# A change to a kernel

A Trainium2 kernel in Tile. Each change is traced through the code before it is run; then its result is given, and at the end why.

## The inputs

From the reference program:

~~~python
kernel_name = 'mk_conv_attn_hybrid_d2_conv_nchw256_1e4387'
~~~

The reference program's inputs, by name, type and shape:

~~~text
x: float32 [4, 256, 64, 64]
L0_conv_w_off: float32 [27, 256, 3, 3]
L0_conv_b_off: float32 [27]
L0_conv_w_conv: float32 [256, 256, 3, 3]
L1_attn_gamma: float32 [256]
L1_attn_beta: float32 [256]
L1_attn_Wq: float32 [256, 256]
L1_attn_Wk: float32 [256, 256]
L1_attn_Wv: float32 [256, 256]
L1_attn_Wg: float32 [256, 256]
L1_attn_bg: float32 [256]
L1_attn_Wo: float32 [256, 256]
L1_attn_bo: float32 [256]
L1_ffn_router_w: float32 [8, 256]
L1_ffn_w1: float32 [8, 256, 256]
L1_ffn_b1: float32 [8, 256]
L1_ffn_w2: float32 [8, 256, 256]
L1_ffn_b2: float32 [8, 256]
~~~

## The kernel

This version passes the check below. Parts that the changes do not touch are left out, as marked.

~~~python
import math
from contextlib import ExitStack
import concourse.bass as bass
import concourse.tile as tile
from concourse import mybir
from concourse.masks import make_identity
from concourse._compat import with_exitstack
F32 = mybir.dt.float32
I32 = mybir.dt.int32
AF = mybir.ActivationFunctionType
ALU = mybir.AluOpType
AX = mybir.AxisListType
PSUM = bass.MemoryType.PSUM
DRAM = bass.MemoryType.DRAM
P = 128
B, C, H, W = 4, 256, 64, 64
HW = H * W
NCH = C // P
K2 = 9
NR = HW // P
NOFF = 3 * K2
QUAD = 32
# ... lines 23 to 29 stand in the diff
STEPS = NR * K2
NGB = 10
AHEAD = NGB + 1
LOAD_AHEAD = 6
FIRST = 32
EARLY = 3
PERIOD = 22
NBLK = HW // BLK
GROUP = 8
EPS = 1e-5
HALVES = 2
HB = NBLK // HALVES
TOK = B * HB * BLK
# ... lines 43 to 50 left out
NG = B * NT
ROW = C + 4
ATT_SCALE = 1.0 / math.sqrt(DHEAD) / math.sqrt(HW)
@with_exitstack
def conv_attn_moe_kernel(
# ... lines 56 to 70 left out
    router_w: bass.AP,
# ... lines 72 to 75 left out
    out: bass.AP,
):
    nc = tc.nc
    V, S, T, G = nc.vector, nc.scalar, nc.tensor, nc.gpsimd
    const = ctx.enter_context(tc.tile_pool(name="const", bufs=1))
    dram = ctx.enter_context(tc.tile_pool(name="dram", bufs=1, space=DRAM))
    ident = const.tile([P, P], F32, name="ident")
# ... lines 83 to 89 stand in the diff
        mv = m.rearrange("p (g s) -> p g s", s=size)
        G.memset(m, value)
        G.affine_select(
            out=mv, in_=mv, compare_op=ALU.is_ge, fill=0.0, base=0,
            pattern=[[-size, P // size], [0, size]], channel_multiplier=1,
        )
        G.affine_select(
            out=mv, in_=mv, compare_op=ALU.is_ge, fill=0.0, base=size - 1,
            pattern=[[size, P // size], [0, size]], channel_multiplier=-1,
        )
        return m
    def per_channel(ap, name):
        t = const.tile([P, NCH], F32, name=name)
        with nc.allow_non_contiguous_dma(reason="a small vector, one element per partition"):
            nc.sync.dma_start(t, ap.rearrange("(ch p) -> p ch", p=P))
        return t
    def load_weight(pool, ap, name):
# ... lines 107 to 114 stand in the diff
                T.transpose(tp[:, ch * P : (ch + 1) * P], w[:, ch * P : (ch + 1) * P], ident)
            wT = pool.tile([P, C], F32, name=f"{name}_wT{n}", tag="sT")
            S.copy(wT, tp)
            for ch in range(NCH):
                T.matmul(
                    pr[:, n, :], wT[:, ch * P : (ch + 1) * P], rw[:, ch, :],
                    start=(ch == 0), stop=(ch == NCH - 1),
                )
# ... lines 123 to 144 stand in the diff
        st = pool.tile([P, NT, V.BN_STATS_DIM], F32, name=f"{name}_st", tag="ln_st")
        mv = pool.tile([P, NT, V.BN_AGGR_DIM], F32, name=f"{name}_mv", tag="ln_mv")
        for i in range(NT):
            V.bn_stats(st[:, i, :], src[:, i, :])
            V.bn_aggr(mv[:, i, :], st[:, i, :])
        r = rstd_of(pool, mv[:, :, 1], NT, name, twice)
        for i in range(NT):
            V.tensor_scalar(
                dst[:, i, :], src[:, i, :], mv[:, i, 0:1], r[:, i : i + 1],
                ALU.subtract, ALU.mult,
            )
    tables = [dram.tile([TH * TW, 2 * C], F32, name=f"table{b}") for b in range(B)]
    t1 = [
        [dram.tile([P, NT, CR], F32, name=f"t1_{b}_{j}") for j in range(NBLK)]
        for b in range(B)
    ]
    with ExitStack() as actx:
        aw = actx.enter_context(tc.tile_pool(name="a_w", bufs=1))
# ... lines 163 to 165 left out
        atmp = actx.enter_context(tc.tile_pool(name="a_tmp", bufs=1))
        ag = actx.enter_context(tc.tile_pool(name="a_gather", bufs=1))
        asm = actx.enter_context(tc.tile_pool(name="a_sm", bufs=5))
        ast = actx.enter_context(tc.tile_pool(name="a_stage", bufs=2))
        ps_tp = actx.enter_context(tc.tile_pool(name="ps_tp", bufs=4, space=PSUM))
        ps_om = actx.enter_context(tc.tile_pool(name="ps_om", bufs=2, space=PSUM))
        ps_acc = actx.enter_context(tc.tile_pool(name="ps_acc", bufs=2, space=PSUM))
        group_mean = block_diagonal(aw, "group_mean", GROUP, 1.0 / GROUP)
        xraw = {}
        def load_image(b):
            t = ax.tile([P, NCH, HW], F32, name=f"xraw{b}", tag="xraw")
            for ch in range(NCH):
                for h in range(2):
                    cols = slice(h * HW // 2, (h + 1) * HW // 2)
# ... lines 180 to 185 left out
        woff_sb = aw.tile([P, NCH, 3, 3, QUAD], F32, name="woff_sb")
        V.memset(woff_sb, 0.0)
        for ch in range(NCH):
# ... lines 189 to 192 left out
        boff_sb = aw.tile([3 * QUAD, 1], F32, name="boff_sb")
        V.memset(boff_sb, 0.0)
        nc.sync.dma_start(boff_sb[QUAD : QUAD + NOFF], b_off.unsqueeze(1))
        tap_sum = aw.tile([3 * QUAD, NOFF], F32, name="tap_sum")
        for kj in range(3):
            ps = slice(kj * QUAD, (kj + 1) * QUAD)
            V.tensor_copy(tap_sum[ps], ident[ps, kj * QUAD : kj * QUAD + NOFF])
        ocs = [aw.tile([3 * QUAD, RB, W], F32, name=f"oc{n}") for n in range(3)]
        for oc in ocs:
            V.memset(oc, 0.0)
# ... lines 203 to 209 stand in the diff
            tv = tables[b].rearrange("(y x) (two c) -> y x two c", x=TW, two=2)
            zv = zeros.rearrange("p (a two c) -> p a two c", a=1, two=2)
            nc.sync.dma_start(tv[0, 1 : W + 1, 0, :], zeros[:W, :C])
            nc.sync.dma_start(tv[H, 1 : W + 1, 1, :], zeros[:W, :C])
            nc.sync.dma_start(tv[H + 1], zv[:TW, 0])
            nc.sync.dma_start(tv[: H + 1, 0], zv[: H + 1, 0])
            nc.sync.dma_start(
                tv[: H + 1, W + 1 :], zv[: H + 1].to_broadcast([H + 1, 2, 2, C])
            )
        grid = aw.tile([P, 2, NR, K2], F32, name="grid")
        taps = aw.tile([P, 2, NR, K2], F32, name="taps")
        gi = atmp.tile([P, 2, NR, K2], I32, name="gi", tag="ki32")
        for half in range(2):
            ps = slice(half * 64, half * 64 + 64)
            G.iota(gi[ps, 0], pattern=[[2, NR], [0, K2]], base=half - 1, channel_multiplier=0)
            G.iota(gi[ps, 1], pattern=[[0, NR], [0, K2]], base=-1, channel_multiplier=1)
        V.tensor_copy(grid, gi)
        ti = atmp.tile([P, 2, NR, K2], I32, name="ti", tag="ki32")
        G.iota(ti[:, 0], pattern=[[0, NR], [1, 3], [0, 3]], base=0, channel_multiplier=0)
        G.iota(ti[:, 1], pattern=[[0, NR], [0, 3], [1, 3]], base=0, channel_multiplier=0)
        V.tensor_copy(taps, ti)
        params, stores = {}, {}
        def pieces(b):
            first, later = [], []
            xr = xraw[b]
            st = asm.tile([P, NCH, NBLK, V.BN_STATS_DIM], F32, name=f"gst{b}", tag="gst", bufs=1)
            mv = asm.tile([P, NCH, V.BN_AGGR_DIM], F32, name=f"gmv{b}", tag="gmv", bufs=2)
            gm = asm.tile([P, NCH], F32, name=f"gm{b}", tag="gm", bufs=2)
            dv = asm.tile([P, NCH], F32, name=f"dv{b}", tag="dv", bufs=2)
            nb = asm.tile([P, NCH], F32, name=f"nb{b}", tag="nb", bufs=2)
# ... lines 240 to 242 left out
            def stats(ch, j):
                V.bn_stats(st[:, ch, j, :], xr[:, ch, j * BLK : (j + 1) * BLK])
                if j == NBLK - 1:
                    V.bn_aggr(mv[:, ch, :], st[:, ch].rearrange("p j s -> p (j s)"))
            def group_of(src):
                pm.append(ps_om.tile([P, NCH], F32, name=f"pm{b}_{len(pm)}", tag="om"))
                T.matmul(pm[-1], group_mean, src, start=True, stop=True)
            def deviations():
                V.tensor_copy(gm, pm[0])
                V.tensor_tensor(dv, mv[:, :, 0], gm, ALU.subtract)
                V.tensor_tensor(dv, dv, dv, ALU.mult)
                V.tensor_tensor(dv, dv, mv[:, :, 1], ALU.add)
            def shift():
                V.scalar_tensor_tensor(nb, gm, -1.0, rs, ALU.mult, ALU.mult)
            n = FIRST
            out_ = later if b else first
            for ch in range(NCH):
                for j in range(NBLK):
                    out_.append((n, lambda ch=ch, j=j: stats(ch, j)))
                    n += 1
            out_.append((n + 1, lambda: group_of(mv[:, :, 0])))
            out_.append((n + 2, deviations))
            out_.append((n + 3, lambda: group_of(dv)))
            out_.append((n + 4, lambda: V.tensor_scalar(ve, pm[1], EPS, None, ALU.add)))
            out_.append(
                (n + 5, lambda: G.tensor_tensor(rs, ve, nhalf[:, :NCH], ALU.pow))
            )
            out_.append((n + 7, shift))
# ... lines 271 to 273 left out
            om = atmp.tile([P, NR, NOFF], F32, name=f"om{b}", tag="om") if b else None
            def block(q, at, table=True, offsets=True, alone=False):
# ... lines 276 to 280 left out
                def norm(ch):
                    if ch == 0:
# ... lines 283 to 286 left out
                        if lo > y0:
                            G.memset(t["xs"][:, :, 0, :], 0.0)
                        if hi < y0 + RB + 2:
                            G.memset(t["xs"][:, :, RB + 1, :], 0.0)
                    to, of = t["xs"][:, ch, lo - y0 : hi - y0], xrv[:, ch, lo:hi]
                    scale, bias = rs[:, ch : ch + 1], nb[:, ch : ch + 1]
                    if alone:
                        V.tensor_scalar(to, of, scale, bias, ALU.mult, ALU.add)
                    else:
                        S.activation(to, of, AF.Identity, bias=bias, scale=scale)
# ... lines 297 to 304 left out
                def leave(i):
# ... lines 306 to 308 left out
                    S.copy(zt[:, i, :], t["tp"])
# ... lines 310 to 320 left out
                def rows_of(n):
                    if n == 0:
                        t["po"] = ps_om.tile([3 * QUAD, RB, W], F32, name=f"po{b}_{q}", tag="om")
# ... lines 324 to 330 left out
                def shifted(kj):
                    ps = slice(kj * QUAD, (kj + 1) * QUAD)
                    to = slice(max(0, 1 - kj), W - max(0, kj - 1))
                    of = slice(max(0, kj - 1), W - max(0, 1 - kj))
                    S.activation(
                        oc[ps, :, to], t["po"][ps, :, of], AF.Identity, bias=boff_sb[ps]
                    )
                def summed(half):
                    if half == 0:
                        t["pt"] = ps_om.tile([P, NT, NOFF], F32, name=f"pt{b}_{q}", tag="om")
                    ocf = oc.rearrange("p y x -> p (y x)")
                    for i in range(half * 2, half * 2 + 2):
# ... lines 343 to 346 left out
                def kept():
                    of[q] = om[:, rows_in(q), :] if b else atmp.tile(
                        [P, NT, NOFF], F32, name=f"om{b}_{q}", tag="om_", bufs=2
# ... lines 350 to 369 left out
            def positions(rows, given, at, each):
# ... lines 371 to 382 left out
                def placed():
                    V.tensor_tensor(
                        tmp("pos", "pos"),
                        given()[:, :, : 2 * K2].rearrange("p r (k two) -> p two r k", two=2),
                        grid[:, :, rows], ALU.add,
                    )
# ... lines 389 to 401 left out
                def add(a, c):
# ... lines 403 to 409 left out
                def other():
# ... lines 411 to 452 left out
            for q in range(EARLY, NBLK):
                at = (q - 2) * NT * K2 + 12
# ... lines 455 to 463 left out
        ss, tps, sTs, accs, outs, last_corner = {}, {}, {}, {}, {}, {}
# ... lines 465 to 479 left out
        def corner0(n):
            b, r, k = split(n)
            ss[n] = asm.tile([P, C], F32, name=f"s{n}", tag="s")
# ... lines 483 to 486 left out
        def corner(n, c):
            if 0 <= n < B * STEPS:
                b, r, k = split(n)
                last_corner[n] = V.scalar_tensor_tensor(
                    ss[n], gs[n % NGB][:, c * C : (c + 1) * C],
                    params[b][1][:, c, r, k : k + 1], ss[n], ALU.mult, ALU.add,
# ... lines 493 to 497 left out
        def turned(n):
            s = ss.pop(n)
# ... lines 500 to 504 left out
        def to_sbuf(n):
            sTs[n] = asm.tile([P, C], F32, name=f"sT{n}", tag="sT")
            S.copy(sTs[n], tps.pop(n))
        def product(n):
            b, r, k = split(n)
            if k == 0:
                accs[n // K2] = ps_acc.tile([P, BLK], F32, name=f"acc{b}_{r}", tag="acc")
# ... lines 512 to 517 left out
                for ch in range(NCH):
                    T.matmul(
                        accs[n // K2][:, C:CR], xraw[b][:, ch, r * P : (r + 1) * P],
                        rwc_sb[:, ch, :], start=False, stop=False,
                    )
            sT = sTs.pop(n)
            for ch in range(NCH):
                T.matmul(
                    accs[n // K2][:, :CR], sT[:, ch * P : (ch + 1) * P], wconv_sb[:, ch, k, :],
                    start=False, stop=(k == K2 - 1 and ch == NCH - 1),
                )
        def done(tile_):
            b, r = divmod(tile_, NR)
            if r % NT == 0:
                outs[b] = ast.tile([P, NT, CR], F32, name=f"o{b}_{r}", tag="o")
            S.copy(outs[b][:, r % NT, :], accs.pop(tile_)[:, :CR])
            if r % NT == NT - 1:
                nc.sync.dma_start(t1[b][r // NT], outs[b])
        borders(0)
        todo = {}
        for when, fn in pieces(0):
            todo.setdefault(when, []).append(fn)
        routed(
            [wconv_sb[:, ch, k, :] for k in range(K2) for ch in range(NCH)], rwc_sb, ps_tp, ps_om,
# ... lines 542 to 544 left out
        with tc.manual_schedule(engines=order):
# ... lines 546 to 552 left out
            for n in range(total + 2):
                b, at = divmod(n + LOAD_AHEAD, STEPS)
                if at == 0 or n == 0:
                    if b + 1 < B:
# ... lines 557 to 559 left out
                        for when, fn in pieces(b + 1):
                            todo.setdefault(b * STEPS + when, []).append(fn)
# ... lines 562 to 572 left out
                for fn in todo.pop(n, ()):
                    fn()
                if n % 2 == 0 and n + NGB < total:
                    g = gather(n + NGB)
                    tc.add_manual_dep(
# ... lines 578 to 581 left out
                        reason="the next gather's buffer",
# ... lines 583 to 585 left out
    STATE = BLK * C // P
    early_state = state_pool.tile([P, HB * B * STATE], F32, name="early_state")
    state = [
        [
            early_state[:, (j * B + b) * STATE : (j * B + b + 1) * STATE] if j < HB
            else state_pool.tile([P, STATE], F32, name=f"st{b}_{j}")
# ... lines 592 to 595 left out
    t2 = {
        (b, j): dram.tile([P, NT, C], F32, name=f"t2_{b}_{j}")
        for b in range(B) for j in range(HB)
# ... lines 599 to 601 left out
    def token_major(b, j):
        return state[b][j].rearrange("p (t c) -> p t c", c=C)
    def transpose_in(psum_pool, src, name):
        for ch in range(NCH):
            tp = psum_pool.tile([P, BLK], F32, name=f"{name}_{ch}", tag="tp")
# ... lines 607 to 613 left out
    def project(psum_pool, w, src, ch, name):
        ps = psum_pool.tile([P, BLK], F32, name=name, tag="mm")
        for ci in range(NCH):
            T.matmul(
                ps, w[:, ci, ch * P : (ch + 1) * P], src[:, ci, :],
                start=(ci == 0), stop=(ci == NCH - 1),
            )
        return ps
    route_pool = ctx.enter_context(tc.tile_pool(name="route", bufs=1))
    wctx = ctx.enter_context(ExitStack())
# ... lines 624 to 630 stand in the diff
    nc.sync.dma_start(bo_sb[:, :C], bo.partition_broadcast(P))
    bo_c = per_channel(bo, "bo_c")
    rsum = route_pool.tile([P, NE], F32, name="rsum")
    gamma_c = per_channel(gamma, "gamma_c")
    beta_c = per_channel(beta, "beta_c")
    bg_c = per_channel(bg, "bg_c")
    with ExitStack() as bctx:
        bw = bctx.enter_context(tc.tile_pool(name="b_w", bufs=1))
        bt = bctx.enter_context(tc.tile_pool(name="b_t", bufs=3))
        bs = bctx.enter_context(tc.tile_pool(name="b_s", bufs=2))
        bqk = bctx.enter_context(tc.tile_pool(name="b_qk", bufs=2 * B + 3))
        ps_tp = bctx.enter_context(tc.tile_pool(name="ps_tpb", bufs=3, space=PSUM))
        ps_mm = bctx.enter_context(tc.tile_pool(name="ps_mmb", bufs=4, space=PSUM))
        wq_sb = load_weight(bw, wq, "wq_sb")
        wk_sb = load_weight(bw, wk, "wk_sb")
        with ExitStack() as ectx:
            et = ectx.enter_context(tc.tile_pool(name="e_t", bufs=1))
            ps_e = ectx.enter_context(tc.tile_pool(name="ps_e", bufs=1, space=PSUM))
# ... lines 649 to 655 stand in the diff
                        pb[:, n, :], alike[:, ch, :] if n == 0 else ones, rw_sb[:, ch, :],
# ... lines 657 to 672 stand in the diff
                        mn[:, ch, :], tp, AF.Identity,
                        scale=gamma_c[:, ch : ch + 1], bias=beta_c[:, ch : ch + 1],
                    )
                q = bqk.tile([P, NCH, BLK], F32, name=f"q{b}_{j}", tag="qk")
                k = bqk.tile([P, NCH, BLK], F32, name=f"k{b}_{j}", tag="qk")
                for w, dst, n in ((wq_sb, q, "q"), (wk_sb, k, "k")):
                    for ch in range(NCH):
                        S.copy(dst[:, ch, :], project(ps_mm, w, mn, ch, f"p{n}{b}_{j}_{ch}"))
                qs.append(q)
                ks.append(k)
            for s_ in range(B):
                for t_ in range(B):
                    for ch in range(NCH):
                        junk = bs.tile([P, BLK], F32, name=f"junk{s_}{t_}{ch}_{j}", tag="junk")
                        V.scalar_tensor_tensor(
                            junk, qs[s_][:, ch, :], 1.0, ks[t_][:, ch, :],
# ... lines 689 to 694 stand in the diff
        T.matmul(pl, head_sum, per_ch.rearrange("p ch n -> p (ch n)"), start=True, stop=True)
        rows = NCH * B
        lg = bw.tile([P, rows, B], F32, name="lg")
        V.tensor_scalar(lg, pl.rearrange("p (r t) -> p r t", t=B), ATT_SCALE, None, ALU.mult)
        mx = bw.tile([P, rows], F32, name="mx")
        V.tensor_reduce(mx, lg, AX.X, ALU.max)
        V.tensor_tensor(
            lg, lg, mx.unsqueeze(2).to_broadcast([P, rows, B]), ALU.subtract
        )
        S.activation(lg, lg, AF.Exp)
        V.tensor_reduce(mx, lg, AX.X, ALU.add)
        V.reciprocal(mx, mx)
        V.tensor_tensor(
            att.rearrange("p ch s t -> p (ch s) t"), lg,
            mx.unsqueeze(2).to_broadcast([P, rows, B]), ALU.mult,
        )
    xs_rows = [dram.tile([NE * CAP + TB, ROW], F32, name=f"xs_rows{g}") for g in range(HALVES)]
    ys_rows = [dram.tile([2 * TOK, C], F32, name=f"ys_rows{g}") for g in range(HALVES)]
    gates = route_pool.tile([P, NBLK, 2, NG], F32, name="gates")
    rank_i = route_pool.tile([P, NE], I32, name="rank_i")
    G.iota(rank_i, pattern=[[-1, NE]], base=NE, channel_multiplier=0)
# ... lines 716 to 718 left out
    G.iota(base0_i, pattern=[[CAP, NE]], base=0, channel_multiplier=0)
# ... lines 720 to 722 left out
    G.memset(earlier, 1.0)
    G.affine_select(
# ... lines 725 to 729 left out
    same_expert = route_pool.tile([P, NE, NG], F32, name="same_expert")
    G.memset(same_expert, 1.0)
    G.memset(same_expert[:, :, 0:1], 0.0)
    place_i = route_pool.tile([P, NT], I32, name="place_i")
    G.iota(place_i, pattern=[[1, NT]], base=0, channel_multiplier=NT)
    place = route_pool.tile([P, NT, ROW - C], F32, name="place")
    G.memset(place, 0.0)
    V.tensor_copy(place[:, :, 0], place_i)
    plan_pool = ctx.enter_context(tc.tile_pool(name="plan", bufs=1, side="right"))
    no_row = plan_pool.tile([P, ROW], F32, name="no_row")
    G.memset(no_row, 0.0)
    G.memset(no_row[:, C : C + 1], float(TOK))
    def over_experts(ap):
        return ap.unsqueeze(2).to_broadcast([P, NG, NE])
    def over_tiles(ap):
        return ap.unsqueeze(1).to_broadcast([P, NG, NE])
    def first_max(pool, lg, name, which):
        m = pool.tile([P, NG], F32, name=f"m{which}_{name}", tag=f"top_m{which}")
        V.tensor_reduce(m, lg, AX.X, ALU.max)
        oh = pool.tile([P, NG, NE], F32, name=f"oh{which}_{name}", tag=f"top_oh{which}", bufs=1)
        V.tensor_tensor(oh, lg, over_experts(m), ALU.is_equal)
        V.tensor_tensor(oh, oh, over_tiles(rank), ALU.mult)
        mr = pool.tile([P, NG], F32, name=f"mr{which}_{name}", tag=f"top_mr{which}")
# ... lines 753 to 755 left out
    bu = ctx.enter_context(tc.tile_pool(name="d_u", bufs=B + 2, side="right"))
    bs = ctx.enter_context(tc.tile_pool(name="d_s", bufs=2, side="right"))
    ps_s = ctx.enter_context(tc.tile_pool(name="ps_sd", bufs=1, space=PSUM))
    with ExitStack() as bctx:
        bt = bctx.enter_context(tc.tile_pool(name="d_t", bufs=2))
        ps_mm = bctx.enter_context(tc.tile_pool(name="ps_mmd", bufs=3, space=PSUM))
        ps_o = bctx.enter_context(tc.tile_pool(name="ps_od", bufs=2, space=PSUM))
        ts, gs, os_, pvs, pos_, lns, us, ss, bases = {}, {}, {}, {}, {}, {}, {}, {}, {}
        def value(j, t_, ch):
            if t_ == 0 and ch == 0:
                for s_ in range(B):
                    os_[j, s_] = bt.tile(
                        [P, NCH, BLK], F32, name=f"mix{s_}_{j}", tag="o", bufs=B
                    )
            pv = pvs[j, t_, ch] = project(
                ps_mm, wv_sb, channel_major(t_, j), ch, f"pv{t_}_{j}_{ch}"
            )
            if t_ == 0:
                for s_ in range(B):
                    S.activation(
                        os_[j, s_][:, ch, :], pv, AF.Copy, scale=att[:, ch, s_, 0:1]
                    )
        def mixed(j, t_, ch, images=range(B)):
            for s_ in images:
                o, a = os_[j, s_][:, ch, :], att[:, ch, s_, t_ : t_ + 1]
                V.scalar_tensor_tensor(o, pvs[j, t_, ch], a, o, ALU.mult, ALU.add)
        def gate(j, b):
            g = gs[j, b] = bt.tile([P, NCH, BLK], F32, name=f"gate{b}_{j}", tag="g")
            for ch in range(NCH):
                S.activation(
                    g[:, ch, :],
                    project(ps_mm, wg_sb, channel_major(b, j), ch, f"pg{b}_{j}_{ch}"),
                    AF.Sigmoid, bias=bg_c[:, ch : ch + 1],
                )
        def residual(j, b):
            for i in range(0, NT, 2):
                t = ts[j, b, i] = bt.tile(
# ... lines 793 to 799 stand in the diff
                V.tensor_tensor(o[:, ch, :], o[:, ch, :], g[:, ch, :], ALU.mult)
        def output(j, b):
            o = os_.pop((j, b))
            for i in range(0, NT, 2):
                po = ps_o.tile([P, 2, BLK], F32, name=f"po{b}_{j}_{i}", tag="po")
                pos_[j, b, i] = po
                for n in range(2):
                    for ch in range(NCH):
                        T.matmul(
                            po[:, n, :CR], o[:, ch, (i + n) * P : (i + n + 1) * P],
                            wo_sb[:, ch, :], start=(ch == 0), stop=(ch == NCH - 1),
                        )
# ... lines 812 to 818 stand in the diff
            for i in range(0, NT, 2):
                po, t = pos_.pop((j, b, i)), ts.pop((j, b, i))
                V.tensor_tensor(r[:, i : i + 2, :], po[:, :, :C], t[:, :, :C], ALU.add)
                n = b * NT + i
                V.tensor_tensor(
                    ss[j][:, n : n + 2, :], po[:, :, C:CR], t[:, :, C:], ALU.add
# ... lines 825 to 852 stand in the diff
            for i in range(NT):
                n = b * NT + i
                S.activation(
                    u[:, i, :C], x_[:, i, :], AF.Identity,
                    bias=nb[:, n : n + 1], scale=r[:, n : n + 1],
# ... lines 858 to 865 stand in the diff
            V.tensor_tensor(lg, lg, mean, ALU.add)
            m1, oh1, mr1 = first_max(bs, lg, f"{j}", 1)
            V.scalar_tensor_tensor(lg, oh1, -3.0e38, lg, ALU.mult, ALU.add)
            m2, oh2, _ = first_max(bs, lg, f"{j}", 2)
            dl = bs.tile([P, NG], F32, name=f"dl{j}", tag="dl")
            V.tensor_tensor(dl, m1, m2, ALU.subtract)
            S.activation(gates[:, j, 0], dl, AF.Sigmoid)
            S.activation(gates[:, j, 1], dl, AF.Sigmoid, scale=-1.0)
            for b in range(B):
                S.copy(us[j, b][:, :, C + 1], mr1[:, b * NT : (b + 1) * NT])
            c = bs.tile([P, NE, NG], F32, name=f"c{j}", tag="c", bufs=1)
            V.tensor_tensor(c.rearrange("p e n -> p n e"), oh1, oh2, ALU.add)
            upto = bs.tile([P, NE, NG], F32, name=f"upto{j}", tag="upto", bufs=1)
            V.tensor_tensor_scan(
                upto.rearrange("p e n -> p (e n)"),
                same_expert.rearrange("p e n -> p (e n)"),
                c.rearrange("p e n -> p (e n)"), 0.0, ALU.mult, ALU.add,
            )
            picked[j] = c, upto, oh1, oh2
        def count(j):
            c, upto, oh1, oh2 = picked[j]
            pp = ps_s.tile([P, NE * NG + NE], F32, name=f"pp{j}", tag="small")
            of_tiles = pp[:, : NE * NG]
            T.matmul(of_tiles, ones, upto.rearrange("p e n -> p (e n)"), start=True, stop=False)
            T.matmul(
                of_tiles, not_earlier, c.rearrange("p e n -> p (e n)"), start=False, stop=True
            )
            T.matmul(pp[:, NE * NG :], ones, upto[:, :, NG - 1], start=True, stop=True)
            picked[j] = pp, oh1, oh2
        waiting = []
        scattered = []
        def placed(j):
            pp, oh1, oh2 = picked.pop(j)
            base = bases[j - 1] if j % HB else base0
            pos = bs.tile([P, NG, NE], F32, name=f"pos{j}", tag="lg", bufs=1)
            V.tensor_tensor(
                pos, pp[:, : NE * NG].rearrange("p (e n) -> p n e", n=NG), over_tiles(base),
                ALU.add,
            )
            after = bs.tile([P, NE], F32, name=f"base{j}", tag="base")
            V.tensor_tensor(after, pp[:, NE * NG :], base, ALU.add)
            bases[j] = after
            slots = bs.tile([P, 2, NG], I32, name=f"slots{j}", tag="slots")
            for k, oh in enumerate((oh1, oh2)):
                V.tensor_tensor(oh, oh, pos, ALU.mult)
                row = bs.tile([P, NG], F32, name=f"row{j}_{k}", tag="row")
                V.tensor_reduce(row, oh, AX.X, ALU.add)
                V.tensor_copy(slots[:, k], row)
            waiting.extend(
                (us[j, n // NT], slots, n, k, xs_rows[j // HB])
                for n in range(NG) for k in range(2)
            )
        def scatter(most):
            for _ in range(min(most, len(waiting))):
                u, slots, n, k, rows_ = waiting.pop(0)
                s = G.indirect_dma_start(
                    out=rows_,
                    out_offset=bass.IndirectOffsetOnAxis(ap=slots[:, k, n : n + 1], axis=0),
                    in_=u[:, n % NT, :], in_offset=None,
                )
                in_turn(s, issued[-1:])
                scattered.append(s)
                tc.declare_no_dep(s.ins, group="scatter", reason="disjoint rows")
                tc.add_to_no_dep_group("scatter", s.ins)
        def block(j):
            last = j > 0
# ... lines 932 to 959 stand in the diff
                mixed(j, 3, 1, [b])
                gated(j, b)
            output(j, 0)
            gate(j, 2)
            for ch in range(NCH):
# ... lines 965 to 993 stand in the diff
            base = bases[(g + 1) * HB - 1]
            ends = plan_pool.tile([P, NE], I32, name=f"ends{g}")
            V.tensor_copy(ends, base)
            nt = bs.tile([P, NE], I32, name=f"nt{g}", tag="nt", bufs=1)
            V.tensor_tensor(base, base, base0, ALU.subtract)
            V.tensor_scalar(base, base, float(TB - 1), None, ALU.add)
            V.tensor_copy(nt, base)
            V.tensor_single_scalar(nt, nt, TB.bit_length() - 1, ALU.arith_shift_right)
            ntf = bs.tile([P, NE], F32, name=f"ntf{g}", tag="ntf", bufs=1)
            V.tensor_copy(ntf, nt)
            yield
            cum = bs.tile([P, NE], F32, name=f"cum{g}", tag="cum", bufs=1)
            V.tensor_copy(cum[:, 0:1], ntf[:, 0:1])
            for e in range(1, NE):
                V.tensor_tensor(
                    cum[:, e : e + 1], cum[:, e - 1 : e], ntf[:, e : e + 1], ALU.add
                )
            yield
            past = bs.tile([P, NTILE, NE], F32, name=f"past{g}", tag="past", bufs=1)
            V.tensor_tensor(
                past, tile_f.unsqueeze(2).to_broadcast([P, NTILE, NE]),
                cum.unsqueeze(1).to_broadcast([P, NTILE, NE]), ALU.is_ge,
            )
            ef = bs.tile([P, NTILE], F32, name=f"ef{g}", tag="ef", bufs=1)
            V.tensor_reduce(ef, past, AX.X, ALU.add)
            yield
            V.tensor_tensor(
                past, past, ntf.unsqueeze(1).to_broadcast([P, NTILE, NE]), ALU.mult
            )
            off = bs.tile([P, NTILE], F32, name=f"off{g}", tag="off", bufs=1)
            V.tensor_reduce(off, past, AX.X, ALU.add)
            yield
            V.tensor_tensor(off, tile_f, off, ALU.subtract)
            V.tensor_scalar(off, off, float(TB), None, ALU.mult)
            V.scalar_tensor_tensor(off, ef, float(CAP), off, ALU.mult, ALU.add)
            V.tensor_scalar(off, off, float(NE * CAP), None, ALU.min)
            V.tensor_scalar(ef, ef, float(NE - 1), None, ALU.min)
# ... lines 1031 to 1036 left out
            V.tensor_scalar(tile_rank, ef, -1.0, float(NE), ALU.mult, ALU.add)
            plans[g] = ends, tile_row, tile_e, tile_rank
        def fill(g):
            for e in range(-1, NE):
# ... lines 1041 to 1045 left out
                s = nc.sync.dma_start(
                    xs_rows[g][bass.ds(end, TB)].rearrange("(p t) c -> p t c", p=P),
                    no_row.unsqueeze(1).to_broadcast([P, NTB, ROW]),
                )
                tc.declare_no_dep(s.ins, group="scatter", reason="disjoint rows")
                tc.add_to_no_dep_group("scatter", s.ins)
                yield
        tile_i = bs.tile([P, NTILE], I32, name="tile_i", tag="ef", bufs=1)
        G.iota(tile_i, pattern=[[1, NTILE]], base=0, channel_multiplier=0)
# ... lines 1055 to 1057 left out
        def experts_in():
            b1_sb = bs.tile([P, NCH, NE], F32, name="b1_sb", tag="b1", bufs=1)
            nc.sync.dma_start(b1_sb, b1.rearrange("(ch p) e -> p ch e", p=P))
            for e in range(NE):
                for w, at in ((w1, 0), (w2, W1ROW)):
                    nc.sync.dma_start(
                        experts[:, e, at : at + NCH * C].rearrange(
# ... lines 1065 to 1076 left out
        for j in range(NBLK):
            block(j)
            if j == HB:
# ... lines 1080 to 1083 left out
            if j == HB + 1:
# ... lines 1085 to 1094 left out
    def fetch(n):
        g, q = tiles[n]
        row = nc.sync.value_load(plans[g][1][0:1, q : q + 1], min_val=0, max_val=NE * CAP)
        xts[n] = mt.tile([P, NTB, ROW], F32, name=f"xt{n}", tag="xt", bufs=XTS)
# ... lines 1099 to 1101 left out
    def weights1(n):
        g, q = tiles[n]
        which[n] = S.value_load(plans[g][2][0:1, q : q + 1], min_val=0, max_val=NE - 1)
        w1s[n] = mw.tile([P, W1ROW], F32, name=f"w1_{n}", tag="w1")
        S.copy(
            w1s[n], experts[:, bass.ds(which[n], 1), :W1ROW].rearrange("p e w -> p (e w)")
        )
    def weights2(n):
        w2s[n] = mw.tile([P, WROW - W1ROW], F32, name=f"w2_{n}", tag="w2")
        S.copy(
            w2s[n],
            experts[:, bass.ds(which.pop(n), 1), W1ROW:].rearrange("p e w -> p (e w)"),
        )
    def turned_in(n):
# ... lines 1116 to 1118 left out
        for ch in range(NCH):
# ... lines 1120 to 1126 left out
        V.tensor_scalar(
            second, xt[:, :, C + 1], plans[g][3][:, q : q + 1], float(TOK),
            ALU.not_equal, ALU.mult,
        )
        places[n] = mt.tile([P, NTB], I32, name=f"to{n}", tag="to", bufs=8)
        V.tensor_tensor(places[n], second, xt[:, :, C], ALU.add)
    def hidden(n):
        w, xT = w1s.pop(n), xTs.pop(n)
        w1_sb = w[:, : NCH * C].rearrange("p (ch o) -> p ch o", ch=NCH)
        hTs[n] = mt.tile([P, NCH, TB], F32, name=f"hT{n}", tag="hT")
        for f in range(NCH):
# ... lines 1138 to 1143 left out
            S.activation(
                hTs[n][:, f, :], ph, AF.Gelu,
                bias=w[:, NCH * C + f : NCH * C + f + 1],
            )
    def result(n):
        g, q = tiles[n]
        w, hT, xt = w2s.pop(n), hTs.pop(n), xts.pop(n)
        w2_sb = w[:, : NCH * C].rearrange("p (ch o) -> p ch o", ch=NCH)
        py = ps_y.tile([P, NTB, C], F32, name=f"py{n}", tag="y")
# ... lines 1153 to 1159 left out
        V.tensor_tensor(
            y, py, w[:, NCH * C :].unsqueeze(1).to_broadcast([P, NTB, C]), ALU.add
        )
        V.tensor_tensor(y, y, xt[:, :, :C], ALU.add)
        to = places.pop(n)
        for i in range(NTB):
            s = G.indirect_dma_start(
# ... lines 1167 to 1171 left out
            tc.declare_no_dep(s.ins, group=f"results {g}", reason="disjoint rows")
# ... lines 1173 to 1182 left out
    def results(g, n):
        j, b, i = ends_at(g, n)
        yv = ys_rows[g].rearrange("(k b j p t) c -> k b j p t c", k=2, b=B, j=HB, p=P)
# ... lines 1186 to 1195 left out
        else:
            rs[g, n] = token_major(b, g * HB + j)[:, i : i + 2]
    def weighed(g, n, k):
        j, b, i = ends_at(g, n)
        r, yk = rs[g, n], yks.pop((g, n, k))
        for t in range(2):
            m = b * NT + i + t
            V.scalar_tensor_tensor(
                r[:, t, :], yk[:, t, :], gates[:, g * HB + j, k, m : m + 1], r[:, t, :],
                ALU.mult, ALU.add,
            )
    def leaving(g, n):
# ... lines 1208 to 1211 left out
        r = rs.pop((g, n))
        tp = (ps_f if g == 0 else ps_tp).tile([P, NCH, 2 * P], F32, name=f"tpo{g}_{n}", tag="tp")
        for ch in range(NCH):
# ... lines 1215 to 1218 left out
        S.copy(oTs[g][:, :, i * P : (i + 2) * P], tp)
    def stored(g, n):
        j, b, i = ends_at(g, n)
        if i:
            first = (g * HB + j) * BLK
            nc.sync.dma_start(
                out[b].rearrange("(ch p) h w -> p ch (h w)", p=P)[:, :, first : first + BLK],
                oTs[g],
            )
    last = NBLK - 1
    planning, filling = plan(1), fill(1)
# ... lines 1230 to 1241 stand in the diff
    for n in range(PIECES):
        when = NTILE + 4 + 2 * n
        at(when, lambda n=n: results(0, n))
        at(when + 2, lambda n=n: (weighed(0, n, 0), weighed(0, n, 1)))
# ... lines 1246 to 1251 stand in the diff
        weights1(0)
        turned_in(0)
        weights1(1)
        turned_in(1)
        hidden(0)
        weights2(0)
        for n in range(total):
# ... lines 1259 to 1267 left out
            for fn in between.pop(n, ()):
                fn()
            scatter(1)
# ... lines 1271 to 1282 left out
def kernel(**inputs):
# ... lines 1284 to 1287 left out
    laid = {
# ... lines 1289 to 1301 left out
        "router_w": a["L1_ffn_router_w"].T,
# ... lines 1303 to 1309 left out
    for name, v in laid.items():
        v = np.ascontiguousarray(v)
        arrays[f"in_{name}"] = v
        args.append(
            nc.dram_tensor(f"in_{name}", v.shape, mybir.dt.from_np(v.dtype), kind="ExternalInput").ap()
        )
    args.append(nc.dram_tensor("out_0", (B, C, H, W), F32, kind="ExternalOutput").ap())
# ... lines 1317 to 1320 left out
~~~

## The check

Each version is built for the chip and then run in the instruction-level simulator with its race detector on. The run must end, and the outputs must be finite and agree with the reference within bounds. A version can fail by a data race, a semaphore race, a deadlock, NaN or inf, wrong values, a read of memory that it has not written, or a refusal by the build. The simulator fills memory that was never written with NaN and refuses most reads of bytes that still belong to an earlier tile. Tile gives a tile its slot at its first write; tiles of one tag take their slots in the order in which the code first writes them, while other ready work may be reordered; a deadlock over slots is found when the kernel is built. The race detector takes semaphore waits and drains, with what follows from them, as order. Queue order serves between TensorE's matmuls and transposes, except in the row-tile case below; on another engine it does not order a compute instruction's write after an earlier compute instruction's read, whatever the distance. It also counts as data races, when nothing orders them, two engines on one PSUM bank and 32-partition quadrant, reads included; two matmuls from different row tiles of one tiling mode into one bank and quadrant; and two Pool instructions in which different Q7 cores both read or both write the same 16 partitions, the cores being counted from each operand's start partition. A wait on an engine's compute instruction covers its earlier compute instructions. Most reads of SBUF or PSUM bytes last written under another tensor's name are refused, padding included.

## Change 1, to the kernel above

~~~diff
--- before.py
+++ after.py
@@ -23,7 +23,8 @@
 TH, TW = H + 2, W + 3
 HEADS, DHEAD = 8, 32
 NE = 8
-CR = C + NE
+NX = NE + 1
+CR = C + NX
 BLK = 512
 NT = BLK // P
 RB = BLK // W
@@ -83,7 +84,7 @@
     make_identity(nc, ident)
     ones = const.tile([P, P], F32, name="ones")
     G.memset(ones, 1.0)
-    nhalf = const.tile([P, 4], F32, name="nhalf")
+    nhalf = const.tile([P, 8], F32, name="nhalf")
     G.memset(nhalf, -0.5)
     def block_diagonal(pool, name, size, value):
         m = pool.tile([P, P], F32, name=name)
@@ -107,8 +108,13 @@
         t = pool.tile([P, NCH, ap.shape[1]], F32, name=name)
         nc.sync.dma_start(t, ap.rearrange("(ch p) o -> p ch o", p=P))
         return t
+    def load_router(pool, name):
+        t = pool.tile([P, NCH, NX], F32, name=name)
+        G.memset(t[:, :, NE:], -1.0 / C)
+        nc.sync.dma_start(t[:, :, :NE], router_w.rearrange("(ch p) o -> p ch o", p=P))
+        return t
     def routed(rows, rw, ps_turned, ps_out, pool, name):
-        pr = ps_out.tile([P, len(rows), NE], F32, name=f"{name}_pr", tag="om")
+        pr = ps_out.tile([P, len(rows), NX], F32, name=f"{name}_pr", tag="om")
         for n, w in enumerate(rows):
             tp = ps_turned.tile([P, C], F32, name=f"{name}_tp{n}", tag="tp")
             for ch in range(NCH):
@@ -123,22 +129,21 @@
         for n, w in enumerate(rows):
             V.tensor_copy(w[:, C:], pr[:, n, :])
     issued = []
+    fixed = []
     def in_turn(ins, others):
-        for other in others:
+        for other in others if not fixed else ():
             tc.add_manual_dep(
                 ins.ins, other.ins.name,
                 mybir.DependencyInfo(mybir.DependencyClass.NoSync, mybir.DependencyReason.DATA),
                 reason="order of issue",
             )
-    def rstd_of(pool, var, n, name, twice=False, into=None):
+    def rstd_of(pool, var, n, name, twice=False):
         ve = pool.tile([P, n], F32, name=f"{name}_ve", tag=f"ve{n}")
         if twice:
             V.tensor_scalar(ve, var, 1.0 + EPS, EPS * EPS, ALU.mult, ALU.add)
         else:
             V.tensor_scalar(ve, var, EPS, None, ALU.add)
-        r = into
-        if into is None:
-            r = pool.tile([P, n], F32, name=f"{name}_rstd", tag=f"rstd{n}")
+        r = pool.tile([P, n], F32, name=f"{name}_rstd", tag=f"rstd{n}")
         issued.append(G.tensor_tensor(r, ve, nhalf[:, :n], ALU.pow))
         return r
     def layernorm(pool, dst, src, name, twice=False):
@@ -203,7 +208,7 @@
         wconv_sb = aw.tile([P, NCH, K2, CR], F32, name="wconv_sb")
         for ch in range(NCH):
             nc.sync.dma_start(wconv_sb[:, ch, :, :C], w_conv[ch * P : (ch + 1) * P])
-        rwc_sb = load_weight(aw, router_w, "rwc_sb")
+        rwc_sb = load_router(aw, "rwc_sb")
         zeros = aw.tile([P, 2 * C], F32, name="zeros")
         G.memset(zeros, 0.0)
         def borders(b):
@@ -624,7 +629,7 @@
     dw = wctx.enter_context(tc.tile_pool(name="d_w", bufs=1))
     wv_sb = load_weight(dw, wv, "wv_sb")
     wg_sb = load_weight(dw, wg, "wg_sb")
-    rw_sb = load_weight(dw, router_w, "rw_sb")
+    rw_sb = load_router(dw, "rw_sb")
     wo_sb = dw.tile([P, NCH, CR], F32, name="wo_sb")
     nc.sync.dma_start(wo_sb[:, :, :C], wo.rearrange("(ch p) o -> p ch o", p=P))
     bo_sb = dw.tile([P, CR], F32, name="bo_sb")
@@ -649,7 +654,7 @@
             routed([wo_sb[:, ch, :] for ch in range(NCH)], rw_sb, ps_tp, ps_e, et, "wo")
             alike = et.tile([P, NCH, P], F32, name="alike")
             V.tensor_copy(alike, bo_c.unsqueeze(2).to_broadcast([P, NCH, P]))
-            pb = ps_e.tile([P, 2, NE], F32, name="pb", tag="om")
+            pb = ps_e.tile([P, 2, NX], F32, name="pb", tag="om")
             for n in range(2):
                 for ch in range(NCH):
                     T.matmul(
@@ -657,16 +662,23 @@
                         start=(ch == 0), stop=(ch == NCH - 1),
                     )
             V.tensor_copy(bo_sb[:, C:], pb[:, 0, :])
-            V.tensor_copy(rsum, pb[:, 1, :])
+            V.tensor_copy(rsum, pb[:, 1, :NE])
         head_sum = block_diagonal(bw, "head_sum", DHEAD, 1.0)
         parts = bw.tile([P, NCH, B * B, NBLK], F32, name="parts")
+        loaded = []
+        def with_bias(b, j):
+            G.dma_start(
+                t1[b][j], bo_sb.unsqueeze(1).to_broadcast([P, NT, CR]), accum_op=ALU.add
+            )
         for j in range(NBLK):
             qs, ks = [], []
             for b in range(B):
-                rows = bt.tile([P, NT, CR], F32, name=f"bt{b}_{j}", tag="t")
-                nc.sync.dma_start(rows, t1[b][j])
-                t = rows[:, :, :C]
+                t = bt.tile([P, NT, C], F32, name=f"bt{b}_{j}", tag="t")
+                nc.sync.dma_start(t, t1[b][j][:, :, :C])
                 layernorm(bs, t, t, f"l1_{b}_{j}", twice=True)
+                if loaded:
+                    with_bias(*loaded.pop())
+                loaded.append((b, j))
                 mn = channel_major(b, j)
                 for ch, tp in transpose_in(ps_tp, t, f"tpb{b}_{j}"):
                     S.activation(
@@ -689,6 +701,7 @@
                             ALU.mult, ALU.mult,
                             accum_out=parts[:, ch, s_ * B + t_, j : j + 1],
                         )
+        with_bias(*loaded.pop())
         per_ch = bw.tile([P, NCH, B * B], F32, name="per_ch")
         V.tensor_reduce(per_ch, parts, AX.X, ALU.add)
         pl = ps_mm.tile([P, NCH * B * B], F32, name="pl", tag="mm")
@@ -793,7 +806,6 @@
                     [P, 2, CR], F32, name=f"dt{b}_{j}_{i}", tag="t", bufs=4
                 )
                 nc.sync.dma_start(t, t1[b][j][:, i : i + 2])
-                V.tensor_tensor(t, t, bo_sb.unsqueeze(1).to_broadcast([P, 2, CR]), ALU.add)
         def gated(j, b):
             o, g = os_[j, b], gs.pop((j, b))
             for ch in range(NCH):
@@ -812,7 +824,7 @@
         def added(j, b):
             r = token_major(b, j)
             if b == 0:
-                ss[j] = bs.tile([P, NG, NE], F32, name=f"s{j}", tag="s")
+                ss[j] = bs.tile([P, NG, NX], F32, name=f"s{j}", tag="s")
                 lns[j] = tuple(
                     bs.tile([P, NG], F32, name=f"{n}{j}", tag=n) for n in ("rstd", "shift")
                 )
@@ -825,28 +837,34 @@
                 )
             if j < HB:
                 nc.sync.dma_start(t2[b, j], r)
-        def stats(j, b):
-            x_ = token_major(b, j)
-            st = bs.tile([P, NT, V.BN_STATS_DIM], F32, name=f"l3st{b}_{j}", tag="ln_st")
-            mv = bs.tile([P, NT, V.BN_AGGR_DIM], F32, name=f"l3mv{b}_{j}", tag="ln_mv")
+        def squares(j, b):
+            x_, mean = token_major(b, j), ss[j][:, :, NE:]
+            u = us[j, b] = bu.tile([P, NT, ROW], F32, name=f"u{b}_{j}", tag="u")
+            if b % 2 == 0:
+                lns[j, b // 2] = bs.tile([P, 2 * NT], F32, name=f"l3var{b}_{j}", tag="var")
             for i in range(NT):
-                V.bn_stats(st[:, i, :], x_[:, i, :])
-            for i in range(NT):
-                V.bn_aggr(mv[:, i, :], st[:, i, :])
-            rstd_of(
-                bs, mv[:, :, 1], NT, f"l3_{b}_{j}", into=lns[j][0][:, b * NT : (b + 1) * NT]
+                n = b * NT + i
+                S.activation(
+                    u[:, i, :C], x_[:, i, :], AF.Square, bias=mean[:, n],
+                    accum_out=lns[j, b // 2][:, n % (2 * NT)].unsqueeze(1),
+                )
+        def pair(half):
+            return slice(half * 2 * NT, (half + 1) * 2 * NT)
+        def rstd(j, half):
+            var = lns.pop((j, half))
+            V.tensor_scalar(var, var, 1.0 / C, EPS, ALU.mult, ALU.add)
+            issued.append(
+                G.tensor_tensor(lns[j][0][:, pair(half)], var, nhalf, ALU.pow)
             )
             in_turn(issued[-1], scattered)
             scattered.clear()
-            lns[j, b] = mv
-        def shift(j, b):
-            r, nb = (x[:, b * NT : (b + 1) * NT] for x in lns[j])
-            mv = lns.pop((j, b))
-            V.scalar_tensor_tensor(nb, mv[:, :, 0], -1.0, r, ALU.mult, ALU.mult)
+        def shift(j, half):
+            r, nb = (x[:, pair(half)] for x in lns[j])
+            V.tensor_tensor(nb, ss[j][:, pair(half), NE], r, ALU.mult)
         def normed(j, b):
             x_ = token_major(b, j)
             r, nb = lns[j]
-            u = us[j, b] = bu.tile([P, NT, ROW], F32, name=f"u{b}_{j}", tag="u")
+            u = us[j, b]
             S.activation(
                 u[:, :, C:], place, AF.Copy, bias=float((b * HB + j % HB) * BLK)
             )
@@ -858,8 +876,8 @@
                 )
         picked = {}
         def pick(j):
-            r, nb = lns.pop(j)
-            lg = ss.pop(j)
+            r, nb = lns[j]
+            lg = ss.pop(j)[:, :, :NE]
             mean = bs.tile([P, NG, NE], F32, name=f"mean{j}", tag="lg", bufs=1)
             V.tensor_tensor(mean, over_tiles(rsum), over_experts(nb), ALU.mult)
             V.tensor_tensor(lg, lg, over_experts(r), ALU.mult)
@@ -932,28 +950,31 @@
             value(j, 0, 0)
             value(j, 0, 1)
             value(j, 1, 0)
-            value(j, 1, 1)
             residual(j, 0)
             if last:
-                shift(j - 1, 3)
-                normed(j - 1, 3)
+                rstd(j - 1, 1)
+            mixed(j, 1, 0)
+            value(j, 1, 1)
+            if last:
+                shift(j - 1, 1)
+            mixed(j, 1, 1)
             gate(j, 0)
             if last:
                 pick(j - 1)
             value(j, 2, 0)
-            mixed(j, 1, 0)
+            mixed(j, 2, 0)
             if last:
+                normed(j - 1, 2)
                 count(j - 1)
             value(j, 2, 1)
-            mixed(j, 1, 1)
+            mixed(j, 2, 1)
             if last:
+                normed(j - 1, 3)
                 placed(j - 1)
             scatter(14)
+            residual(j, 1)
             value(j, 3, 0)
-            mixed(j, 2, 0)
-            residual(j, 1)
             value(j, 3, 1)
-            mixed(j, 2, 1)
             gate(j, 1)
             for b in range(2):
                 mixed(j, 3, 0, [b])
@@ -965,29 +986,27 @@
                 mixed(j, 3, ch, [2, 3])
             output(j, 1)
             added(j, 0)
-            stats(j, 0)
             scatter(4)
             gated(j, 2)
             gate(j, 3)
             added(j, 1)
-            shift(j, 0)
-            normed(j, 0)
-            stats(j, 1)
-            scatter(4)
+            squares(j, 0)
             output(j, 2)
             residual(j, 2)
             gated(j, 3)
+            squares(j, 1)
             output(j, 3)
-            shift(j, 1)
-            normed(j, 1)
+            scatter(4)
             added(j, 2)
-            stats(j, 2)
+            rstd(j, 0)
             scatter(5)
             residual(j, 3)
-            shift(j, 2)
-            normed(j, 2)
+            squares(j, 2)
             added(j, 3)
-            stats(j, 3)
+            shift(j, 0)
+            squares(j, 3)
+            normed(j, 0)
+            normed(j, 1)
             scatter(len(waiting))
         plans = {}
         def plan(g):
@@ -1230,12 +1249,13 @@
     between = {}
     def at(n, fn):
         between.setdefault(n, []).append(fn)
-    at(0, lambda: (shift(last, 3), normed(last, 3)))
-    at(2, lambda: pick(last))
-    at(3, lambda: count(last))
-    at(4, lambda: placed(last))
+    at(0, lambda: rstd(last, 1))
+    at(1, lambda: (shift(last, 1), normed(last, 2)))
+    at(2, lambda: (pick(last), normed(last, 3)))
+    at(4, lambda: count(last))
+    at(5, lambda: placed(last))
     for n in range(6):
-        at(6 + n, lambda: next(planning, None))
+        at(7 + n, lambda: next(planning, None))
     for n in range(NE + 1):
         at(40 + n, lambda: next(filling, None))
     PIECES = 2 * HB * B
@@ -1246,6 +1266,7 @@
         at(when + 3, lambda n=n: leaving(0, n))
         at(when + 4, lambda n=n: stored(0, n))
     with tc.manual_schedule(engines={nc.sync.engine, nc.gpsimd.engine}):
+        fixed.append(True)
         total = len(tiles)
         for n in range(FETCH):
             fetch(n)
~~~

### Trace

1. The diff, hunk by hunk.
- `NX = NE + 1`, `CR = C + NX`: router columns go from 8 to 9 and CR from 264 to 265.
- `nhalf` widens to [P, 8].
- `load_router` fills column NE with -1/C. `routed` and `pb` take NX columns.
- `in_turn` adds nothing once `fixed` is set. `rstd_of` loses `into`.
- Phase B loads only C columns of t1. `with_bias` accumulates `bo_sb` into t1 by a Pool DMA, and `residual` loses its add.
- `stats` becomes `squares` (ACT Square with an accumulator, tag "var"). `rstd` and `shift` work on pairs of images. The `u` tile is first written in `squares`.
- `pick` keeps `lns[j]` and slices `ss` to NE.
- `block`, the `at(...)` list and `fixed` are reordered or added.

2. Do the wider columns fit? `po[:, n, :CR]` takes 265 of the 512 fp32 in its bank. `accs` is [P, 512]. `pr` is 18 x 9 = 162 fp32, inside one bank. `w[:, C:]` has 9 columns and `pr[:, n, :]` has 9. `pb[:, 0, :]` goes to `bo_sb[:, C:]`, 9 to 9, and `rsum` takes `:NE`. Shapes agree.

3. Is column 8 the negated mean? Each weight row times a column of -1/C gives minus its mean, and the raw-image term uses the same `rwc_sb`. The bias column comes from `alike` times that column. `added` sums `po[:, :, C:CR]` and `t[:, :, C:]`, so `ss[j][:, :, 8]` is -mean of r. Square with `bias=mean[:, n]` gives (x - mean)^2, and `1.0 / C, EPS` turns the sum into variance + EPS. `nb = ss[..., NE] * r` is -mean*rstd, as before. The arithmetic holds.

4. Does the bias reach t1 at the right time? The B phase loads `t1[b][j][:, :, :C]` and then, one image later, issues `with_bias`. The layer norm there must see no bias, and it works on its SBUF copy. Tile records the write after the read on the DRAM tile. `residual` reads afterwards, another tracked dependency. An accumulating DMA is SWDGE-only, and `G.dma_start` is that queue. The Trainium skill's DMA page warns that an accumulating DMA beside another access of the same bytes needs a semaphore wait; the tracked dependencies supply it. The last image is covered by the call after the loop. `bo_sb` is fully written before: its first C columns by DMA, the rest by the `pb` copy.

5. Slots of "var", two buffers: the first half of j is written in `squares(j, 0)` and `squares(j, 1)`, then read by `rstd(j, 0)`. The second half is written by `squares(j, 2)` and `squares(j, 3)`, then read by `rstd(j, 1)` in block j+1, before `squares(j+1, 0)`. Column `n % 8` gives 0..3 for even b and 4..7 for odd b. No column is missed.

6. Slots of `u`, six buffers: u(j, 2) reuses the slot of u(j-1, 0), and u(j, 3) that of u(j-1, 1). Those need scatters 0..15 of block j-1. Before `squares(j, 2)` the code has emitted 14 + 4 + 4 + 5 = 27. u(j, 0) needs u(j-2, 2), emptied in block j-1. No cycle forms.

7. PSUM "mm", three buffers: after `value(j, 3, 0)` and `value(j, 3, 1)` two slots are held, and `gate(j, 1)` passes its two channels through the third. Tag "t", four buffers: `residual(j, 0)` and `residual(j, 1)` fill it, and `residual(j, 2)` follows `added(j, 0)`. The order is realisable.

8. Now the tail columns of `u`. `normed` writes `S.activation(u[:, :, C:], place, AF.Copy, bias=float((b * HB + j % HB) * BLK))`. That is ROW - C = 4 columns, C to C+3, so C+1 is included. `pick` writes `S.copy(us[j, b][:, :, C + 1], mr1[...])` for all four b. Which comes last? In the old block `normed(j-1, 3)` preceded `pick(j-1)`, and images 0..2 were normed in the block before. In the new block the order is `pick(j - 1)`, then `normed(j - 1, 2)`, then `normed(j - 1, 3)`. Both writes are on ACT to the same tile, and Tile keeps the write-after-write order of the code. For images 2 and 3, column C+1 therefore ends as place[..., 1] + bias = 0 + bias.

9. Real numbers, j-1 = 0: with HB = 4 (eight blocks over two halves), image 2 gets bias 2*4*512 = 4096 and image 3 gets 6144. The ranks are 1 to 8. The tail loop puts `normed(last, 2)` at 1, before `pick` at 2, but `normed(last, 3)` comes after `pick` within 2. So image 3 of the last block is hit too.

10. Are the clobbered bytes used? `placed` queues the scatters after both `normed` calls, so the rows carry 4096 or so at C+1. `turned_in` computes `xt[:, :, C + 1]` not_equal `plans[g][3]`, times TOK. The tile rank lies between 1 and 8, so the test is always true, and both of a token's rows get place TOK + token. The row `token` in the first half of `ys_rows[g]` is written by nobody for images 2 and 3 of g = 0. The second-half row is written twice, by scatters declared to have disjoint rows.

11. What reads them? `results` views `ys_rows[g]` as (k b j p t), and `weighed(0, n, 0)` multiplies the k = 0 rows by the gate and adds them to r. For b = 2 those rows were never written, so they hold the simulator's NaN. The printed lines show no initial write of `ys_rows`; part of the surrounding code is left out. NaN times a gate stays NaN through `leaving` to `out`.

12. The twice-written rows are a possible race: two Pool DMAs for one row, with no recorded dependency between them. Whether they overlap depends on which expert tiles are near each other and on slot waits in unprinted lines. The missing rows do not depend on any schedule.

13. Remaining places. `count` at 4 and `placed` at 5 leave 32 scatters at trips 5..36, before `filling` at 40. `planning` at 7..12 follows `placed`. `lns[j]` kept in `pick` is needed by the late `normed`. These hold.

14. Weighing: the certain fault is `normed` after `pick`, which overwrites the first-choice rank. First-choice result rows stay unwritten for images 2 and 3, and their NaN should reach the residual and output. A refused unwritten read is the nearest alternative label, then a race on the doubled rows. Forecast: fails with NaN.

Verdict before the run: it produces NaN or inf (chance of passing: 3 in 100).

### Result

The version produced NaN or inf.

~~~text
NonfiniteError: ys_rows0_22534 has 65536 nan elements, 100%
~~~

## Trying a fix

Step 8 found it, with steps 10 and 11 for the path: the late `normed` overwrites the rank at C+1. The 65536 NaN elements, 100%, of `ys_rows0` equal one `results` piece of P * 2 * C. The repair can write the tail before `pick`; `squares`, which creates `u`, serves all images.

~~~diff
--- before.py
+++ after.py
@@ -841,4 +841,7 @@
             x_, mean = token_major(b, j), ss[j][:, :, NE:]
             u = us[j, b] = bu.tile([P, NT, ROW], F32, name=f"u{b}_{j}", tag="u")
+            S.activation(
+                u[:, :, C:], place, AF.Copy, bias=float((b * HB + j % HB) * BLK)
+            )
             if b % 2 == 0:
                 lns[j, b // 2] = bs.tile([P, 2 * NT], F32, name=f"l3var{b}_{j}", tag="var")
@@ -866,7 +869,4 @@
             r, nb = lns[j]
             u = us[j, b]
-            S.activation(
-                u[:, :, C:], place, AF.Copy, bias=float((b * HB + j % HB) * BLK)
-            )
             for i in range(NT):
                 n = b * NT + i
~~~

All four `squares` calls of a block precede its `pick`, in the loop and in the tail, so the rank is the last write to C+1 and `normed` now touches only the first C columns. The first write of `u` stays in `squares`, so its six slots are claimed in the same order and no space is added. A second fault behind the NaN, such as a race in unprinted scheduling lines, remains possible but less likely. Chance of passing: 84 in 100.

The patched version passed the check.

The pass confirms that the tail columns written in `squares` leave the rank from `pick` standing; the patched version was not run on a chip. The patch cures the fault and gives up no part of the change. The piece shape P * 2 * C in the cause rests on left-out lines of `results`, though `weighed` supports it with two tiles per piece. The two hunks are one move of the same write and were run only together.

## Why change 1 failed

The rule comes from the code: of two ordered writes to the same bytes, the later one stays. In the kernel before the change, every `normed` preceded the `pick` of its block, in the loop and in the tail, so the constant fill came first and the rank last. A chip would be harmed too, since first choices would be read from unwritten DRAM (not run).

The trace in hindsight. The forecast was right. Step 8 decided it by asking which write to column C+1 comes last; steps 9 to 11 carried it to unwritten rows, and all four hold.

The result settles the doubt in step 11, which rested partly on left-out lines: nothing fills those rows beforehand. The run stopped on `ys_rows0`, so the path through `leaving` to `out` was not reached.

Step 12's possible race, two writes to one row, was not reported. It has the same cause, and the patched version lacks it. Step 4 relied on dependencies that Tile tracks; the patched version keeps the accumulating DMAs and passed.

To carry over. When a change moves a helper past another that writes the same tile, compare every column range the two write and check which write comes last. Here one helper's constant fill covered a column that the other had set.
